# Embedding-bag MLP: Pool index split and row gathers ordered by semaphores instead of drains, with the dense hidden layer moved inside the pooled buffer

A Trainium2 kernel in raw Bass, reviewed for correctness before it was run.

## The reference

~~~python
import numpy as np
import jax
import jax.numpy as jnp
def _softmax(x, axis=-1):
    return jax.nn.softmax(x, axis=axis)
def _gelu(x):
    return jax.nn.gelu(x, approximate=True)
def _silu(x):
    return jax.nn.silu(x)
def _sigmoid(x):
    return jax.nn.sigmoid(x)
def _layernorm(x, axis=-1, eps=1e-05):
    m = jnp.mean(x, axis=axis, keepdims=True)
    v = jnp.var(x, axis=axis, keepdims=True)
    return (x - m) / jnp.sqrt(v + eps)
def _scatter_add(tgt, idx, src, axis=0):
    return tgt.at[idx].add(src)
def _segment_sum(src, seg, n):
    return jax.ops.segment_sum(src, seg, n)
kernel_name = 'mk_rec_standalone_d1_rec_r8_f362c4'
def setup_inputs(seed: int=0):
    np.random.seed(seed)
    _w = jnp.asarray
    def _rec_inputs():
        import jax
        import jax.numpy as jnp
        _rk = jax.random.key(seed)
        r_dense_features = -0.000520686 + 1.00062 * jax.random.normal(jax.random.fold_in(_rk, 1), (512, 512), jnp.float32)
        r_sparse_features = jax.random.randint(jax.random.fold_in(_rk, 2), (26, 512, 50), 0, 12500, jnp.int32)
        return (r_dense_features, r_sparse_features)
    r_dense_features, r_sparse_features = _rec_inputs()
    def _L0_rec_setup():
        import jax, jax.numpy as jnp
        import numpy as np
        NUM_TABLES = 26
        NUM_EMB = 12500
        EMB_DIM = 64
        DENSE_DIM = 512
        BATCH = 512
        BAG = 50
        HIDDEN_OUT = 512
        def _mlp(x, w1, b1, w2, b2):
            h = jax.nn.relu(x @ w1.T + b1)
            return jax.nn.relu(h @ w2.T + b2)
        key = jax.random.key(seed)
        ks = jax.random.split(key, 12)
        dense_features = jax.random.normal(ks[0], (BATCH, DENSE_DIM), dtype=jnp.float32)
        sparse_features = jax.random.randint(ks[1], (NUM_TABLES, BATCH, BAG), 0, NUM_EMB, dtype=jnp.int64)
        emb_tables = jax.random.normal(ks[2], (NUM_TABLES, NUM_EMB, EMB_DIM), dtype=jnp.float32) * 0.01
        d_w1 = jax.random.normal(ks[3], (DENSE_DIM, DENSE_DIM), dtype=jnp.float32) * (1.0 / np.sqrt(DENSE_DIM))
        d_b1 = jnp.zeros((DENSE_DIM,), dtype=jnp.float32)
        d_w2 = jax.random.normal(ks[4], (EMB_DIM, DENSE_DIM), dtype=jnp.float32) * (1.0 / np.sqrt(DENSE_DIM))
        d_b2 = jnp.zeros((EMB_DIM,), dtype=jnp.float32)
        feat_dim = EMB_DIM * NUM_TABLES + EMB_DIM
        o_w1 = jax.random.normal(ks[5], (HIDDEN_OUT, feat_dim), dtype=jnp.float32) * (1.0 / np.sqrt(feat_dim))
        o_b1 = jnp.zeros((HIDDEN_OUT,), dtype=jnp.float32)
        o_w2 = jax.random.normal(ks[6], (1, HIDDEN_OUT), dtype=jnp.float32) * (1.0 / np.sqrt(HIDDEN_OUT))
        o_b2 = jnp.zeros((1,), dtype=jnp.float32)
        return dict(dense_features=dense_features, sparse_features=sparse_features, emb_tables=emb_tables, d_w1=d_w1, d_b1=d_b1, d_w2=d_w2, d_b2=d_b2, o_w1=o_w1, o_b1=o_b1, o_w2=o_w2, o_b2=o_b2)
    _L0_rec_all = _L0_rec_setup()
    _L0_rec_in = {k: v for k, v in _L0_rec_all.items() if k in ('emb_tables', 'd_w1', 'd_b1', 'd_w2', 'd_b2', 'o_w1', 'o_b1', 'o_w2', 'o_b2')}
    del _L0_rec_all
    return {'r_dense_features': r_dense_features, 'r_sparse_features': r_sparse_features, 'L0_rec_emb_tables': _L0_rec_in['emb_tables'], 'L0_rec_d_w1': _L0_rec_in['d_w1'], 'L0_rec_d_b1': _L0_rec_in['d_b1'], 'L0_rec_d_w2': _L0_rec_in['d_w2'], 'L0_rec_d_b2': _L0_rec_in['d_b2'], 'L0_rec_o_w1': _L0_rec_in['o_w1'], 'L0_rec_o_b1': _L0_rec_in['o_b1'], 'L0_rec_o_w2': _L0_rec_in['o_w2'], 'L0_rec_o_b2': _L0_rec_in['o_b2']}
def reference(r_dense_features, r_sparse_features, L0_rec_emb_tables, L0_rec_d_w1, L0_rec_d_b1, L0_rec_d_w2, L0_rec_d_b2, L0_rec_o_w1, L0_rec_o_b1, L0_rec_o_w2, L0_rec_o_b2):
    import jax
    import jax.numpy as jnp
    def _L0_rec_ref(dense_features, sparse_features, emb_tables, d_w1, d_b1, d_w2, d_b2, o_w1, o_b1, o_w2, o_b2):
        import jax, jax.numpy as jnp
        import numpy as np
        NUM_TABLES = 26
        NUM_EMB = 12500
        EMB_DIM = 64
        DENSE_DIM = 512
        BATCH = 512
        BAG = 50
        HIDDEN_OUT = 512
        def _mlp(x, w1, b1, w2, b2):
            h = jax.nn.relu(x @ w1.T + b1)
            return jax.nn.relu(h @ w2.T + b2)
        dense_x = _mlp(dense_features, d_w1, d_b1, d_w2, d_b2)
        pooled = jax.vmap(lambda tbl, idx: jnp.take(tbl, idx, axis=0).sum(axis=1))(emb_tables, sparse_features)
        B = dense_features.shape[0]
        emb_x = jnp.transpose(pooled, (1, 0, 2)).reshape(B, -1)
        features = jnp.concatenate([dense_x, emb_x], axis=1)
        logits = _mlp(features, o_w1, o_b1, o_w2, o_b2)
        return logits
    y = _L0_rec_ref(r_dense_features, r_sparse_features, L0_rec_emb_tables, L0_rec_d_w1, L0_rec_d_b1, L0_rec_d_w2, L0_rec_d_b2, L0_rec_o_w1, L0_rec_o_b1, L0_rec_o_w2, L0_rec_o_b2)
    return y
_drawn_inputs = setup_inputs
def setup_inputs(seed=0):
    import zlib
    import numpy as np
    out = dict(_drawn_inputs(seed))
    spreads = {'L0_rec_d_b1': (0.0, 0.1), 'L0_rec_d_b2': (0.0, 0.1), 'L0_rec_o_b1': (0.0, 0.1)}
    factors = {}
    for name, (base, spread) in spreads.items():
        noise = np.random.default_rng([zlib.crc32(name.encode()), seed]).standard_normal(out[name].shape)
        drawn = base * np.exp(spread * noise) if base else spread * noise
        out[name] = jnp.asarray(drawn.astype(out[name].dtype))
    for name, factor in factors.items():
        out[name] = (out[name] * factor).astype(out[name].dtype)
    return out
~~~

## The kernel before

This version gave wrong values:

~~~text
output 0 (512, 1): relative error 1.011e+00 (under 2e-2 is asked for); farthest at (114, 0): 0.68245929479599 for 0.0846913605928421
~~~

~~~python
from contextlib import ExitStack
import concourse.bass as bass
from concourse import mybir
def embedding_bag_mlp_program(nc, dense_T, bag_index, gather_index, tables, d_w1T, d_b1, d_w2T, d_b2,
                              o_w1T, o_b1, o_w2T, o_b2, logits):
    fp32, bf16, i32 = mybir.dt.float32, mybir.dt.bfloat16, mybir.dt.int32
    ALU = mybir.AluOpType
    ACT = mybir.ActivationFunctionType
    AX = mybir.AxisListType
    P = 128
    ALL, V, E = tables.shape
    STEPS, G, _, GN = gather_index.shape
    T = ALL - G
    DD, B = dense_T.shape
    HID = o_w1T.shape[1]
    BAG = 50
    ROWS = -(-V // P)
    LAST = V - (P - 1) * ROWS
    HALF = P // 2
    SLOT = P
    NSLOT = B // SLOT
    PAIRS = SLOT // 2
    GROUP = 512 // ROWS
    CHUNK = 2 * GROUP
    GROUPS = [(q, min(GROUP, PAIRS - q)) for q in range(0, PAIRS, GROUP)]
    CHUNKS = [(q, min(CHUNK, PAIRS - q)) for q in range(0, PAIRS, CHUNK)]
    NC, NG = len(CHUNKS), len(GROUPS)
    AHEAD = 2
    PIECES = 7
    PW = ROWS // PIECES * E
    PIECE_AT = {(1, 1): 0, (1, 4): 1, (2, 0): 2, (2, 3): 3, (2, 5): 4, (3, 1): 5, (3, 4): 6}
    SUM_AT = {(1, 0): 0, (3, 0): 1}
    MAGIC = 1.5 * 2.0 ** 23
    KD, KH, KF = DD // P, HID // P, ALL * E // P
    GJ = GN // NSLOT
    assert ROWS % PIECES == 0 and T % 2 == 0 and NSLOT % 2 == 0 and NSLOT * NC % 2 == 0
    assert NSLOT * NG % 2 == 0 and BAG <= HALF
    assert G == 4 and STEPS * GJ == BAG and STEPS == T // 2 - 1
    ctx = ExitStack()
    with ctx:
        def sb(name, shape, dt):
            return ctx.enter_context(nc.sbuf_tensor(name, shape, dt))
        def pb(name, shape, dt=fp32):
            return ctx.enter_context(nc.psum_tensor(name, shape, dt))
        def sem(name):
            return ctx.enter_context(nc.semaphore(name))
        tab = [sb(f"table{i}", [P, ROWS * E], fp32) for i in range(2)]
        res = [sb(f"residual{i}", [P, ROWS * E], fp32) for i in range(2)]
        counts = [sb(f"counts{i}", [P, SLOT * ROWS], bf16) for i in range(2)]
        oh_hi = [sb(f"onehot_hi{i}", [P, CHUNK, P], bf16) for i in range(2)]
        oh_lo = [sb(f"onehot_lo{i}", [P, CHUNK, ROWS], bf16) for i in range(2)]
        pooled = sb("pooled", [P, NSLOT * ALL * E], fp32)
        idx = [sb(f"bag_index{i}", [P, B // 2], fp32) for i in range(2)]
        hi2 = [sb(f"hi_twice{i}", [P, B // 2, 2], bf16) for i in range(2)]
        lo2 = [sb(f"lo_twice{i}", [P, B // 2, 2], bf16) for i in range(2)]
        quot, hi_f = (sb(n, [P, B // 2], fp32) for n in ("quotient", "hi_float"))
        minus_mid = sb("minus_mid_row", [P, 1], fp32)
        g_raw = [sb(f"gather_index{i}", [P, GN], i32) for i in range(2)]
        g_row = [sb(f"gather_row{i}", [P, GN], i32) for i in range(2)]
        g_base = sb("gather_base", [P, G, GN], i32)
        g_buf = [sb(f"gathered_rows{i}", [P, NSLOT, GJ, E], fp32) for i in range(2)]
        g_sum = [sb(f"gathered_sum{i}", [P, NSLOT, E], fp32) for i in range(2)]
        ramp = sb("ramp", [P, P], bf16)
        ident = sb("ident", [P, P], fp32)
        part_sum = [sb(f"part_sum{i}", [P, E], fp32) for i in range(2)]
        dense_x = sb("dense_x", [E, B], fp32)
        b_d1 = sb("bias_d1", [P, KH], fp32)
        b_d2 = sb("bias_d2", [E, 1], fp32)
        b_o1 = sb("bias_o1", [P, KH], fp32)
        b_o2 = sb("bias_o2", [1, 1], fp32)
        w_o2 = sb("weight_o2", [P, KH], fp32)
        out_row = hi_f[0:1, :], quot[0:1, :]
        parts = [x[:, :].bitcast(bf16) for x in tab]
        parts_h = [x.rearrange("p (w h) -> p w h", h=2) for x in parts]
        res_h = [x[:, :].bitcast(bf16).rearrange("p (w h) -> p w h", h=2) for x in res]
        pooled_s = pooled[:, :].rearrange("p (s f) -> p s f", s=NSLOT)
        xT = res[1][:, 0:KD * B].rearrange("p (k n) -> p k n", k=KD)
        w_d1 = res[1][:, KD * B:KD * (B + HID)].rearrange("p (k n) -> p k n", k=KD)
        w_d2 = res[1][:, KD * (B + HID):KD * (B + HID) + KH * E].rearrange("p (k n) -> p k n", k=KH)
        h_d = pooled[:, 0:KH * B].rearrange("p (k n) -> p k n", k=KH)
        KW = (ROWS * E) // HID
        w_a = tab[0][:, 0:KW * HID].rearrange("p (k n) -> p k n", k=KW)
        w_b = res[0][:, 0:(KF - KW) * HID].rearrange("p (k n) -> p k n", k=KF - KW)
        w_dense = res[0][0:E, (KF - KW) * HID:(KF - KW + 1) * HID]
        h_o = res[1][:, 0:KH * B].rearrange("p (k n) -> p k n", k=KH)
        KC = (KF + 1) // 2
        feat = [counts[k // KC][:, :].bitcast(fp32)[:, (k % KC) * B:(k % KC + 1) * B] for k in range(KF)]
        w_feat = [w_a[:, k, :] if k < KW else w_b[:, k - KW, :] for k in range(KF)]
        ps_cnt = [pb(f"ps_counts{i}", [P, 2, 512]) for i in range(2)]
        ps_acc = [pb(f"ps_pooled{i}", [P, 512]) for i in range(2)]
        ps_mlp = [pb(f"ps_mlp{i}", [P, 512]) for i in range(2)]
        constants = sem("constants")
        tails_zero = sem("tails_zero")
        table_loaded = [sem(f"table_loaded{i}") for i in range(2)]
        index_loaded = [sem(f"index_loaded{i}") for i in range(2)]
        index_split = sem("index_split")
        onehot_ready = sem("onehot_ready")
        group_ready = sem("group_ready")
        counts_ready = sem("counts_ready")
        residual_ready = sem("residual_ready")
        parts_ready = sem("parts_ready")
        slot_done = sem("slot_done")
        reduced = sem("reduced")
        acc_free = sem("acc_free")
        g_loaded = [sem(f"gather_index_loaded{i}") for i in range(2)]
        gathered = [sem(f"gathered{i}") for i in range(2)]
        g_summed = sem("gather_summed")
        g_zero = sem("gather_zero")
        dense_loaded = sem("dense_loaded")
        weights_loaded = sem("weights_loaded")
        mlp_ready = sem("mlp_ready")
        mlp_used = sem("mlp_used")
        feat_ready = sem("feat_ready")
        feat_used = [sem(f"feat_used{i}") for i in range(2)]
        out_stored = sem("out_stored")
        GT, CT = NSLOT * NG, NSLOT * NC
        LOADS = 3 * 16
        LOOPS = T // 2 - 1
        def groups_before(s, c):
            return s * NG + min(2 * c, NG)
        block = ctx.enter_context(nc.Block())
        @block.sync
        def _(sp):
            def load_table(t, i):
                for p0, p1 in ((0, 112), (112, P - 1)):
                    sp.dma_start(tab[i][p0:p1, :],
                                 tables[t, p0 * ROWS:p1 * ROWS, :].rearrange("(p r) e -> p (r e)", r=ROWS)
                                 ).then_inc(table_loaded[i], 16)
                sp.dma_start(tab[i][P - 1:P, 0:LAST * E],
                             tables[t, (P - 1) * ROWS:V, :].rearrange("(p r) e -> p (r e)", p=1)
                             ).then_inc(table_loaded[i], 16)
            sp.wait_ge(tails_zero, 2)
            load_table(0, 0)
            with nc.allow_non_contiguous_dma(reason="bias columns, once"):
                for dst, src in ((xT, dense_T.rearrange("(k p) n -> p k n", p=P)),
                                 (w_d1, d_w1T.rearrange("(k p) n -> p k n", p=P)),
                                 (w_d2, d_w2T.rearrange("(k p) n -> p k n", p=P)),
                                 (b_d1[:, :], d_b1.rearrange("(k p) -> p k", p=P)),
                                 (b_d2[:, :], d_b2.rearrange("(p n) -> p n", n=1)),
                                 (b_o1[:, :], o_b1.rearrange("(k p) -> p k", p=P)),
                                 (b_o2[:, :], o_b2.rearrange("(p n) -> p n", n=1)),
                                 (w_o2[:, :], o_w2T.rearrange("(k p) n -> p (k n)", p=P))):
                    sp.dma_start(dst, src).then_inc(dense_loaded, 16)
            load_table(1, 1)
            with sp.Fori(0, LOOPS) as u:
                sp.wait_ge(slot_done, u * (2 * NSLOT) + NSLOT)
                load_table(u * 2 + 2, 0)
                sp.wait_ge(slot_done, u * (2 * NSLOT) + 2 * NSLOT)
                load_table(u * 2 + 3, 1)
            sp.wait_ge(slot_done, (T - 1) * NSLOT)
            for dst, src in ((w_a, o_w1T[E:E + KW * P, :].rearrange("(k p) n -> p k n", p=P)),
                             (w_b, o_w1T[E + KW * P:, :].rearrange("(k p) n -> p k n", p=P)),
                             (w_dense, o_w1T[0:E, :])):
                sp.dma_start(dst, src).then_inc(weights_loaded, 16)
            sp.wait_ge(mlp_used, 2 * KH + 3)
            for h in range(2):
                sp.dma_start(logits[h * (B // 2):(h + 1) * (B // 2), :].rearrange("b n -> n b"), out_row[h]
                             ).then_inc(out_stored, 16)
            sp.wait_ge(out_stored, 32)
        @block.gpsimd
        def _(pool):
            nc.gpsimd.iota(ramp[:, :], pattern=[[1, P]], base=0, channel_multiplier=0,
                           allow_small_or_imprecise_dtypes=True).then_inc(constants, 1)
            nc.gpsimd.memset(ident[:, :], 0.0).then_inc(constants, 1)
            pool.wait_ge(constants, 2)
            nc.gpsimd.affine_select(out=ident[:, :], in_=ident[:, :], compare_op=ALU.not_equal, fill=1.0,
                                    base=0, pattern=[[-1, P]], channel_multiplier=1).then_inc(constants, 1)
            nc.gpsimd.memset(minus_mid[:, :], -(ROWS - 1) / 2.0)
            nc.gpsimd.iota(g_base[:, :, :], pattern=[[V, G], [0, GN]], base=T * V, channel_multiplier=0)
            pool.drain()
            def load_index(t, i):
                pool.dma_start(idx[i][:, :], bag_index[t, :, :]).then_inc(index_loaded[i], 16)
            def split_index(t, i, turn, load):
                two = [P, B // 2, 2]
                pool.wait_ge(index_loaded[i], turn * 16 + 16)
                nc.gpsimd.tensor_tensor(quot[:, :], idx[i][:, :], minus_mid[:, :].broadcast_to([P, B // 2]), ALU.add)
                pool.drain()
                nc.gpsimd.tensor_scalar(hi_f[:, :], quot[:, :], 1.0 / ROWS, MAGIC, ALU.mult, ALU.add)
                pool.drain()
                nc.gpsimd.tensor_scalar(quot[:, :], hi_f[:, :], -MAGIC, 1.0, ALU.add, ALU.mult)
                pool.drain()
                nc.gpsimd.tensor_scalar(hi_f[:, :], quot[:, :], -float(ROWS), 0.0, ALU.mult, ALU.add)
                pool.drain()
                if not (isinstance(t, int) and t < 2):
                    pool.wait_ge(onehot_ready, t * CT - CT)
                nc.gpsimd.tensor_tensor(lo2[i][:, :, :], idx[i][:, :].unsqueeze(2).broadcast_to(two),
                                        hi_f[:, :].unsqueeze(2).broadcast_to(two), ALU.add
                                        ).then_inc(index_split, 1)
                nc.gpsimd.tensor_copy(hi2[i][:, :, :], quot[:, :].unsqueeze(2).broadcast_to(two)
                                      ).then_inc(index_split, 1)
                pool.drain()
                if load:
                    load_index(t + 2, i)
            def load_gather_index(step, g):
                pool.dma_start(g_raw[g % 2][:, :], gather_index[step, g, :, :]).then_inc(g_loaded[g % 2], 16)
            def gather(step, g, load):
                h = g % 2
                n = step * G + g
                pool.wait_ge(g_loaded[h], step * (8 * G) + (g // 2 + 1) * 16)
                if g >= 2 or not isinstance(step, int) or step >= 1:
                    pool.wait_ge(g_summed, n - 1)
                nc.gpsimd.tensor_tensor(g_row[h][:, :], g_raw[h][:, :], g_base[:, g, :], ALU.add)
                pool.drain()
                if load:
                    load_gather_index(*((step, g + 2) if g < 2 else (step + 1, g - 2)))
                for x in range(GN):
                    s_, j = divmod(x, GJ)
                    nc.gpsimd.indirect_dma_start(g_buf[h][:, s_, j, :], None, tables.rearrange("t v e -> (t v) e"),
                                                 bass.IndirectOffsetOnAxis(g_row[h][:, x:x + 1], 0)
                                                 ).then_inc(gathered[h], 16)
            load_index(0, 0)
            load_index(1, 1)
            load_gather_index(0, 0)
            load_gather_index(0, 1)
            split_index(0, 0, 0, True)
            split_index(1, 1, 0, True)
            gather(0, 0, True)
            def beside(u, last):
                for i in range(2):
                    gather(u, 2 * i + 1, not (last and i == 1))
                    if i == 0:
                        gather(u, 2, not last)
                    elif not last:
                        gather(u + 1, 0, True)
                    split_index(u * 2 + i + 2, i, u + 1, not last)
            with pool.Fori(0, STEPS - 1) as u:
                beside(u, False)
            beside(STEPS - 1, True)
        @block.vector
        def _(dve):
            def onehots(t, i, n):
                k, c = divmod(n, NC)
                q0, m = CHUNKS[c]
                if n == 0:
                    dve.wait_ge(index_split, t * 2 + 2)
                if n >= 2 or not isinstance(t, int) or t >= 1:
                    dve.wait_ge(group_ready, t * GT + groups_before(*divmod(n - 1, NC)))
                col = k * PAIRS + q0
                for dst, src, w in ((oh_hi[n % 2], hi2[i], P), (oh_lo[n % 2], lo2[i], ROWS)):
                    shape = [P, m, w // 2, 2]
                    last = nc.vector.tensor_tensor(
                        dst[:, 0:m, :].rearrange("p m (w two) -> p m w two", two=2),
                        src[:, col:col + m, :].unsqueeze(2).broadcast_to(shape),
                        ramp[:, 0:w].rearrange("p (w two) -> p w two", two=2).unsqueeze(1).broadcast_to(shape),
                        ALU.is_equal)
                last.then_inc(onehot_ready, 1)
            def residual(t, i, x, turn):
                if x == 0:
                    dve.wait_ge(table_loaded[i], turn * LOADS + LOADS)
                w = slice(x * PW, (x + 1) * PW)
                nc.vector.tensor_tensor(res[i][:, w], tab[i][:, w], parts_h[i][:, w, 1], ALU.subtract
                                        ).then_inc(residual_ready, 1)
            def last_part(t, i, x):
                w = slice(x * PW, (x + 1) * PW)
                dve.wait_ge(residual_ready, t * PIECES + x + 1)
                nc.vector.tensor_tensor(parts_h[i][:, w, 0], res[i][:, w], res_h[i][:, w, 1], ALU.subtract
                                        ).then_inc(parts_ready, 1)
            def pool_slot(t, k):
                s = t * NSLOT + k
                acc = ps_acc[k % 2]
                dve.wait_ge(slot_done, s + 1)
                nc.vector.tensor_reduce(part_sum[k % 2][:, :], acc[:, 0:2 * E].rearrange("p (e h) -> p e h", h=2),
                                        AX.X, ALU.add).then_inc(reduced, 1)
                dve.wait_ge(reduced, s + 1)
                nc.vector.tensor_tensor(pooled_s[:, k, bass.ds(t * E, E)], part_sum[k % 2][:, :], acc[:, 2 * E:3 * E],
                                        ALU.add).then_inc(acc_free, 1)
            def sum_gathered(step, g):
                h = g % 2
                n = step * G + g
                f = slice((T + g) * E, (T + g + 1) * E)
                dve.wait_ge(gathered[h], step * (8 * G * GN) + (g // 2 + 1) * (16 * GN))
                nc.vector.tensor_reduce(g_sum[h][:, :, :], g_buf[h][:, :, :, :].rearrange("p s j e -> p s e j"),
                                        AX.X, ALU.add).then_inc(g_summed, 1)
                dve.wait_ge(g_summed, n + 1)
                nc.vector.tensor_tensor(pooled_s[:, :, f], pooled_s[:, :, f], g_sum[h][:, :, :], ALU.add)
            def table(t, i, turn_next, last, step):
                for k in range(NSLOT):
                    for p in range(NC):
                        if step is not None and (k, p) in SUM_AT:
                            sum_gathered(step, 2 * i + SUM_AT[k, p])
                        n = (k + 1) * NC + AHEAD + p
                        x = None if last else PIECE_AT.get((k, p))
                        if x is not None:
                            residual(t + 1, 1 - i, x, turn_next)
                        if n < CT:
                            onehots(t, i, n)
                        elif not last:
                            onehots(t + 1, 1 - i, n - CT)
                        if x is not None:
                            last_part(t + 1, 1 - i, x)
                    pool_slot(t, k)
            nc.vector.memset(part_sum[0][:, :], 0.0).then_inc(acc_free, 2)
            for i in range(2):
                nc.vector.memset(tab[i][96:P, LAST * E:], 0.0).then_inc(tails_zero, 1)
            nc.vector.memset(pooled_s[:, :, T * E:], 0.0).then_inc(g_zero, 1)
            dve.wait_ge(g_zero, 1)
            dve.wait_ge(constants, 1)
            for n in range(NC + AHEAD):
                onehots(0, 0, n)
                if n >= AHEAD:
                    residual(0, 0, n - AHEAD, 0)
                    last_part(0, 0, n - AHEAD)
            dve.wait_ge(mlp_used, KH + 1)
            with dve.Fori(0, LOOPS) as u:
                table(u * 2, 0, u, False, u)
                table(u * 2 + 1, 1, u + 1, False, u)
            table(T - 2, 0, LOOPS, False, None)
            table(T - 1, 1, None, True, None)
            for k in range(1, KF, 2):
                dve.wait_ge(feat_ready, k + 1)
                nc.vector.tensor_copy(feat[k], ps_mlp[1][:, :]).then_inc(feat_used[1], 1)
        @block.scalar
        def _(act):
            def copy_counts(t, n):
                k, g = divmod(n, NG)
                q0, m = GROUPS[g]
                out = counts[k % 2][:, :].rearrange("p (h x) -> p h x", h=2)
                act.wait_ge(group_ready, t * GT + n + 1)
                nc.scalar.activation(out[:, :, q0 * ROWS:(q0 + m) * ROWS], ps_cnt[n % 2][:, :, 0:m * ROWS],
                                     ACT.Copy).then_inc(counts_ready, 1)
            def relu(dst, ps, bias, n):
                act.wait_ge(mlp_ready, n)
                nc.scalar.activation(dst, ps, ACT.Relu, bias=bias).then_inc(mlp_used, 1)
            def table(t, last):
                for n in range(NG, GT):
                    copy_counts(t, n)
                if not last:
                    for n in range(NG):
                        copy_counts(t + 1, n)
            for n in range(NG):
                copy_counts(0, n)
            act.wait_ge(dense_loaded, 8 * 16)
            for m in range(KH):
                relu(h_d[:, m, :], ps_mlp[m % 2][:, :], b_d1[:, m:m + 1], m + 1)
            relu(dense_x[:, :], ps_mlp[KH % 2][0:E, :], b_d2[:, :], KH + 1)
            with act.Fori(0, LOOPS) as u:
                table(u * 2, False)
                table(u * 2 + 1, False)
            table(T - 2, False)
            table(T - 1, True)
            for k in range(0, KF, 2):
                act.wait_ge(feat_ready, k + 1)
                nc.scalar.activation(feat[k], ps_mlp[0][:, :], ACT.Copy).then_inc(feat_used[0], 1)
            for m in range(KH):
                relu(h_o[:, m, :], ps_mlp[m % 2][:, :], b_o1[:, m:m + 1], KH + 1 + m + 1)
            for h in range(2):
                relu(out_row[h], ps_mlp[KH % 2][0:1, h * (B // 2):(h + 1) * (B // 2)], b_o2[:, :], 2 * KH + 2)
        @block.tensor
        def _(pe):
            def count_group(t, n):
                k, g = divmod(n, NG)
                q0, m = GROUPS[g]
                c = g // 2
                ch = k * NC + c
                pe.wait_ge(onehot_ready, t * CT + ch + 1)
                if n >= 2 or not isinstance(t, int) or t >= 1:
                    pe.wait_ge(counts_ready, t * GT + n - 1)
                for q in range(m):
                    for h in range(2):
                        j = slice(h * HALF, h * HALF + BAG)
                        x = q0 + q - CHUNKS[c][0]
                        last = nc.tensor.matmul(ps_cnt[n % 2][:, h, q * ROWS:(q + 1) * ROWS],
                                                oh_hi[ch % 2][j, x, :], oh_lo[ch % 2][j, x, :],
                                                start=True, stop=True)
                last.then_inc(group_ready, 1)
            def accumulate(t, i, k, l0, l1):
                acc = ps_acc[k % 2]
                cnt = counts[k % 2][:, :].rearrange("p (b l) -> p b l", l=ROWS)
                if l0 == 0:
                    if k == 0:
                        pe.wait_ge(parts_ready, t * PIECES + PIECES)
                    pe.wait_ge(counts_ready, t * GT + (k + 1) * NG)
                    pe.wait_ge(acc_free, t * NSLOT + k + 1)
                for l in range(l0, l1):
                    e = slice(l * E, (l + 1) * E)
                    nc.tensor.matmul(acc[:, 0:2 * E], cnt[:, :, l], parts[i][:, 2 * l * E:2 * (l + 1) * E],
                                     start=(l == 0), stop=(l == ROWS - 1), skip_group_check=True)
                    last = nc.tensor.matmul(acc[:, 2 * E:3 * E], cnt[:, :, l], res_h[i][:, e, 1],
                                            start=False, stop=(l == ROWS - 1), skip_group_check=True)
                if l1 == ROWS:
                    last.then_inc(slot_done, 1)
            def table(t, i, last):
                for k in range(NSLOT):
                    for g in range(NG):
                        n = (k + 1) * NG + g
                        if n < GT:
                            count_group(t, n)
                        elif not last:
                            count_group(t + 1, n - GT)
                        accumulate(t, i, k, g * ROWS // NG, (g + 1) * ROWS // NG)
            def layer(ps, lhs, rhs, n):
                if n >= 3:
                    pe.wait_ge(mlp_used, n - 2)
                for k, (a, b) in enumerate(zip(lhs, rhs)):
                    last = nc.tensor.matmul(ps, a, b, start=(k == 0), stop=(k == len(lhs) - 1))
                last.then_inc(mlp_ready, 1)
            for n in range(NG):
                count_group(0, n)
            pe.wait_ge(dense_loaded, 8 * 16)
            for m in range(KH):
                layer(ps_mlp[m % 2][:, :], [w_d1[:, k, m * P:(m + 1) * P] for k in range(KD)],
                      [xT[:, k, :] for k in range(KD)], m + 1)
            pe.wait_ge(mlp_used, KH)
            layer(ps_mlp[KH % 2][0:E, :], [w_d2[:, k, :] for k in range(KH)],
                  [h_d[:, k, :] for k in range(KH)], KH + 1)
            with pe.Fori(0, LOOPS) as u:
                table(u * 2, 0, False)
                table(u * 2 + 1, 1, False)
            table(T - 2, 0, False)
            table(T - 1, 1, True)
            pe.wait_ge(acc_free, T * NSLOT + 2)
            pe.wait_ge(constants, 3)
            pe.wait_ge(mlp_used, KH + 1)
            for k in range(KF):
                if k >= 2:
                    pe.wait_ge(feat_used[k % 2], k // 2)
                for s in range(NSLOT):
                    last = nc.tensor.transpose(ps_mlp[k % 2][:, s * P:(s + 1) * P],
                                               pooled_s[:, s, k * P:(k + 1) * P], ident[:, :])
                last.then_inc(feat_ready, 1)
            pe.wait_ge(weights_loaded, 3 * 16)
            pe.wait_ge(feat_used[0], (KF + 1) // 2)
            pe.wait_ge(feat_used[1], KF // 2)
            for m in range(KH):
                c = slice(m * P, (m + 1) * P)
                layer(ps_mlp[m % 2][:, :], [w_dense[:, c]] + [w[:, c] for w in w_feat],
                      [dense_x[:, :]] + feat, KH + 1 + m + 1)
            pe.wait_ge(mlp_used, 2 * KH + 1)
            layer(ps_mlp[KH % 2][0:1, :], [w_o2[:, k:k + 1] for k in range(KH)],
                  [h_o[:, k, :] for k in range(KH)], 2 * KH + 2)
def kernel(r_dense_features, r_sparse_features, L0_rec_emb_tables, L0_rec_d_w1, L0_rec_d_b1, L0_rec_d_w2,
           L0_rec_d_b2, L0_rec_o_w1, L0_rec_o_b1, L0_rec_o_w2, L0_rec_o_b2):
    import concourse.bacc as bacc
    import numpy as np
    from concourse.bass_utils import run_bass_kernel_spmd
    a = np.asarray
    sparse = a(r_sparse_features)
    tables, batch, bag = sparse.shape
    by_pair = sparse.reshape(tables, batch // 128, 2, 64, bag).transpose(0, 2, 4, 1, 3)
    by_pair = np.pad(by_pair, ((0, 0), (0, 0), (0, 64 - bag), (0, 0), (0, 0)))
    gathered, steps = 4, 10
    by_step = sparse[tables - gathered:].reshape(gathered, batch // 128, 128, steps, bag // steps)
    by_step = by_step.transpose(3, 0, 2, 1, 4).reshape(steps, gathered, 128, -1)
    arrays = {
        "dense_T": a(r_dense_features).T,
        "bag_index": by_pair.reshape(tables, 128, batch // 2),
        "gather_index": by_step,
        "tables": a(L0_rec_emb_tables),
        "d_w1T": a(L0_rec_d_w1).T,
        "d_b1": a(L0_rec_d_b1),
        "d_w2T": a(L0_rec_d_w2).T,
        "d_b2": a(L0_rec_d_b2),
        "o_w1T": a(L0_rec_o_w1).T,
        "o_b1": a(L0_rec_o_b1),
        "o_w2T": a(L0_rec_o_w2).T,
        "o_b2": a(L0_rec_o_b2),
    }
    arrays = {n: np.ascontiguousarray(x) for n, x in arrays.items()}
    nc = bacc.Bacc("TRN2", target_bir_lowering=False, num_devices=1)
    args = [nc.dram_tensor(n, x.shape, mybir.dt.from_np(x.dtype), kind="ExternalInput").ap()
            for n, x in arrays.items()]
    out = nc.dram_tensor("logits", (batch, 1), mybir.dt.float32, kind="ExternalOutput").ap()
    embedding_bag_mlp_program(nc, *args, out)
    r = run_bass_kernel_spmd(nc, [arrays], core_ids=[0])
    return r.results[0]["logits"]
~~~

## The change

The dense MLP's hidden activations now occupy the first 512 columns of each pooled slot, so the zeroed accumulator columns of the four gathered tables stay untouched. On the Pool engine, the index split becomes single-operation steps against constant columns, each ordered by `index_steps`. Gather rows are computed one batch ahead into four `g_row` buffers and released by `rows_ready` and `g_free`. Pool can then issue its indirect DMAs without draining.

~~~diff
--- before.py
+++ after.py
@@ -53,11 +53,11 @@
         idx = [sb(f"bag_index{i}", [P, B // 2], fp32) for i in range(2)]
         hi2 = [sb(f"hi_twice{i}", [P, B // 2, 2], bf16) for i in range(2)]
         lo2 = [sb(f"lo_twice{i}", [P, B // 2, 2], bf16) for i in range(2)]
         quot, hi_f = (sb(n, [P, B // 2], fp32) for n in ("quotient", "hi_float"))
-        minus_mid = sb("minus_mid_row", [P, 1], fp32)
+        step_const = sb("step_constants", [P, 5], fp32)
         g_raw = [sb(f"gather_index{i}", [P, GN], i32) for i in range(2)]
-        g_row = [sb(f"gather_row{i}", [P, GN], i32) for i in range(2)]
+        g_row = [sb(f"gather_row{i}", [P, GN], i32) for i in range(G)]
         g_base = sb("gather_base", [P, G, GN], i32)
         g_buf = [sb(f"gathered_rows{i}", [P, NSLOT, GJ, E], fp32) for i in range(2)]
         g_sum = [sb(f"gathered_sum{i}", [P, NSLOT, E], fp32) for i in range(2)]
         ramp = sb("ramp", [P, P], bf16)
@@ -76,9 +76,9 @@
         pooled_s = pooled[:, :].rearrange("p (s f) -> p s f", s=NSLOT)
         xT = res[1][:, 0:KD * B].rearrange("p (k n) -> p k n", k=KD)
         w_d1 = res[1][:, KD * B:KD * (B + HID)].rearrange("p (k n) -> p k n", k=KD)
         w_d2 = res[1][:, KD * (B + HID):KD * (B + HID) + KH * E].rearrange("p (k n) -> p k n", k=KH)
-        h_d = pooled[:, 0:KH * B].rearrange("p (k n) -> p k n", k=KH)
+        h_d = pooled_s[:, 0:KH, 0:B]
         KW = (ROWS * E) // HID
         w_a = tab[0][:, 0:KW * HID].rearrange("p (k n) -> p k n", k=KW)
         w_b = res[0][:, 0:(KF - KW) * HID].rearrange("p (k n) -> p k n", k=KF - KW)
         w_dense = res[0][0:E, (KF - KW) * HID:(KF - KW + 1) * HID]
@@ -92,8 +92,9 @@
         constants = sem("constants")
         tails_zero = sem("tails_zero")
         table_loaded = [sem(f"table_loaded{i}") for i in range(2)]
         index_loaded = [sem(f"index_loaded{i}") for i in range(2)]
+        index_steps = sem("index_steps")
         index_split = sem("index_split")
         onehot_ready = sem("onehot_ready")
         group_ready = sem("group_ready")
         counts_ready = sem("counts_ready")
@@ -103,9 +104,10 @@
         reduced = sem("reduced")
         acc_free = sem("acc_free")
         g_loaded = [sem(f"gather_index_loaded{i}") for i in range(2)]
         gathered = [sem(f"gathered{i}") for i in range(2)]
-        g_summed = sem("gather_summed")
+        rows_ready = sem("rows_ready")
+        g_free = sem("gather_buffer_free")
         g_zero = sem("gather_zero")
         dense_loaded = sem("dense_loaded")
         weights_loaded = sem("weights_loaded")
         mlp_ready = sem("mlp_ready")
@@ -164,66 +166,81 @@
             nc.gpsimd.memset(ident[:, :], 0.0).then_inc(constants, 1)
             pool.wait_ge(constants, 2)
             nc.gpsimd.affine_select(out=ident[:, :], in_=ident[:, :], compare_op=ALU.not_equal, fill=1.0,
                                     base=0, pattern=[[-1, P]], channel_multiplier=1).then_inc(constants, 1)
-            nc.gpsimd.memset(minus_mid[:, :], -(ROWS - 1) / 2.0)
+            for c, v in enumerate((-(ROWS - 1) / 2.0, 1.0 / ROWS, MAGIC, -MAGIC, -float(ROWS))):
+                nc.gpsimd.memset(step_const[:, c:c + 1], v)
             nc.gpsimd.iota(g_base[:, :, :], pattern=[[V, G], [0, GN]], base=T * V, channel_multiplier=0)
             pool.drain()
             def load_index(t, i):
                 pool.dma_start(idx[i][:, :], bag_index[t, :, :]).then_inc(index_loaded[i], 16)
-            def split_index(t, i, turn, load):
-                two = [P, B // 2, 2]
+            def split_index(t, i, turn):
+                one, two = [P, B // 2], [P, B // 2, 2]
                 pool.wait_ge(index_loaded[i], turn * 16 + 16)
-                nc.gpsimd.tensor_tensor(quot[:, :], idx[i][:, :], minus_mid[:, :].broadcast_to([P, B // 2]), ALU.add)
-                pool.drain()
-                nc.gpsimd.tensor_scalar(hi_f[:, :], quot[:, :], 1.0 / ROWS, MAGIC, ALU.mult, ALU.add)
-                pool.drain()
-                nc.gpsimd.tensor_scalar(quot[:, :], hi_f[:, :], -MAGIC, 1.0, ALU.add, ALU.mult)
-                pool.drain()
-                nc.gpsimd.tensor_scalar(hi_f[:, :], quot[:, :], -float(ROWS), 0.0, ALU.mult, ALU.add)
-                pool.drain()
+                if not (isinstance(t, int) and t < 1):
+                    pool.wait_ge(index_split, t * 2)
+                src, n = idx[i], t * 5
+                for c, (dst, op) in enumerate(((quot, ALU.add), (hi_f, ALU.mult), (quot, ALU.add),
+                                               (hi_f, ALU.add), (quot, ALU.mult))):
+                    if c > 0:
+                        pool.wait_ge(index_steps, n + c)
+                    nc.gpsimd.tensor_tensor(dst[:, :], src[:, :], step_const[:, c:c + 1].broadcast_to(one), op
+                                            ).then_inc(index_steps, 1)
+                    src = dst
                 if not (isinstance(t, int) and t < 2):
                     pool.wait_ge(onehot_ready, t * CT - CT)
+                pool.wait_ge(index_steps, n + 5)
                 nc.gpsimd.tensor_tensor(lo2[i][:, :, :], idx[i][:, :].unsqueeze(2).broadcast_to(two),
-                                        hi_f[:, :].unsqueeze(2).broadcast_to(two), ALU.add
+                                        quot[:, :].unsqueeze(2).broadcast_to(two), ALU.add
                                         ).then_inc(index_split, 1)
-                nc.gpsimd.tensor_copy(hi2[i][:, :, :], quot[:, :].unsqueeze(2).broadcast_to(two)
+                nc.gpsimd.tensor_copy(hi2[i][:, :, :], hi_f[:, :].unsqueeze(2).broadcast_to(two)
                                       ).then_inc(index_split, 1)
-                pool.drain()
-                if load:
-                    load_index(t + 2, i)
             def load_gather_index(step, g):
                 pool.dma_start(g_raw[g % 2][:, :], gather_index[step, g, :, :]).then_inc(g_loaded[g % 2], 16)
-            def gather(step, g, load):
+            def rows(step, g, tables_split):
+                step, g = (step, g) if g < G else (step + 1, g - G)
+                n = step * G + g
+                if tables_split is not None:
+                    pool.wait_ge(index_split, tables_split * 2)
+                if not (isinstance(step, int) and n == 0):
+                    pool.wait_ge(rows_ready, n)
+                    pool.wait_ge(g_free, n)
+                pool.wait_ge(g_loaded[g % 2], step * (8 * G) + (g // 2 + 1) * 16)
+                nc.gpsimd.tensor_tensor(g_row[g][:, :], g_raw[g % 2][:, :], g_base[:, g, :], ALU.add
+                                        ).then_inc(rows_ready, 1)
+            def gather(step, g):
                 h = g % 2
-                n = step * G + g
-                pool.wait_ge(g_loaded[h], step * (8 * G) + (g // 2 + 1) * 16)
-                if g >= 2 or not isinstance(step, int) or step >= 1:
-                    pool.wait_ge(g_summed, n - 1)
-                nc.gpsimd.tensor_tensor(g_row[h][:, :], g_raw[h][:, :], g_base[:, g, :], ALU.add)
-                pool.drain()
-                if load:
-                    load_gather_index(*((step, g + 2) if g < 2 else (step + 1, g - 2)))
                 for x in range(GN):
                     s_, j = divmod(x, GJ)
                     nc.gpsimd.indirect_dma_start(g_buf[h][:, s_, j, :], None, tables.rearrange("t v e -> (t v) e"),
-                                                 bass.IndirectOffsetOnAxis(g_row[h][:, x:x + 1], 0)
+                                                 bass.IndirectOffsetOnAxis(g_row[g][:, x:x + 1], 0)
                                                  ).then_inc(gathered[h], 16)
+            def batch(step, g, tables_split=None, index=None, left=G):
+                if g + 1 < left:
+                    rows(step, g + 1, tables_split)
+                else:
+                    pool.wait_ge(rows_ready, STEPS * G)
+                if g + 2 < left:
+                    load_gather_index(*((step, g + 2) if g + 2 < G else (step + 1, g + 2 - G)))
+                if index is not None:
+                    load_index(*index)
+                gather(step, g)
             load_index(0, 0)
             load_index(1, 1)
             load_gather_index(0, 0)
             load_gather_index(0, 1)
-            split_index(0, 0, 0, True)
-            split_index(1, 1, 0, True)
-            gather(0, 0, True)
+            split_index(0, 0, 0)
+            split_index(1, 1, 0)
+            rows(0, 0, 2)
+            batch(0, 0, 2, (2, 0), 2 * G)
             def beside(u, last):
+                left = G if last else 2 * G
                 for i in range(2):
-                    gather(u, 2 * i + 1, not (last and i == 1))
-                    if i == 0:
-                        gather(u, 2, not last)
-                    elif not last:
-                        gather(u + 1, 0, True)
-                    split_index(u * 2 + i + 2, i, u + 1, not last)
+                    t = u * 2 + i
+                    batch(u, 2 * i + 1, t + 2, None if last and i else (t + 3, 1 - i), left)
+                    if 2 * i + 2 < left:
+                        batch(*((u, 2) if i == 0 else (u + 1, 0)), left=left if i == 0 else G)
+                    split_index(t + 2, i, u + 1)
             with pool.Fori(0, STEPS - 1) as u:
                 beside(u, False)
             beside(STEPS - 1, True)
         @block.vector
@@ -269,10 +286,10 @@
                 n = step * G + g
                 f = slice((T + g) * E, (T + g + 1) * E)
                 dve.wait_ge(gathered[h], step * (8 * G * GN) + (g // 2 + 1) * (16 * GN))
                 nc.vector.tensor_reduce(g_sum[h][:, :, :], g_buf[h][:, :, :, :].rearrange("p s j e -> p s e j"),
-                                        AX.X, ALU.add).then_inc(g_summed, 1)
-                dve.wait_ge(g_summed, n + 1)
+                                        AX.X, ALU.add).then_inc(g_free, 1)
+                dve.wait_ge(g_free, n + 3)
                 nc.vector.tensor_tensor(pooled_s[:, :, f], pooled_s[:, :, f], g_sum[h][:, :, :], ALU.add)
             def table(t, i, turn_next, last, step):
                 for k in range(NSLOT):
                     for p in range(NC):
@@ -292,8 +309,9 @@
             nc.vector.memset(part_sum[0][:, :], 0.0).then_inc(acc_free, 2)
             for i in range(2):
                 nc.vector.memset(tab[i][96:P, LAST * E:], 0.0).then_inc(tails_zero, 1)
             nc.vector.memset(pooled_s[:, :, T * E:], 0.0).then_inc(g_zero, 1)
+            nc.vector.memset(part_sum[1][:, :], 0.0).then_inc(g_free, 2)
             dve.wait_ge(g_zero, 1)
             dve.wait_ge(constants, 1)
             for n in range(NC + AHEAD):
                 onehots(0, 0, n)
~~~

## The check

The check is the build for the chip, then a run in the instruction-level simulator with its race detector on. The run must end, and the outputs must be finite and agree with the reference within bounds. The ways it can end:

A. it passes
B. a data race: two accesses to the same memory (SBUF, PSUM or DRAM) that nothing orders, a PSUM bank conflict among them
C. a semaphore race: a wait that different increments can meet, or an increment or clear that is not ordered with a wait and can change what the wait sees
D. deadlock or hang: instructions wait on each other for ever, whether the build finds the cycle, the simulator stops, or the run times out
E. NaN or inf turns up in an output or on the way
F. wrong values: finite, but they differ from the reference by more than the check allows
G. a read of memory that was never written or still holds another tile's data, or an access out of bounds
H. the build refuses the kernel: no space, an operand or instruction that the hardware rules do not allow, or a check of the builder such as low-precision accumulation
I. the chip stops the program with an error

## The review, before the run

Sizes: T=22, G=4, GN=20, STEPS=10, NSLOT=4, NC=7, CT=28, NG=13, ROWS=98.

**Earlier wrong values.** `h_d` was `pooled[:, 0:2048]`. It covered slot 0's gathered columns 1408–1663, which DVE had zeroed. `h_d = pooled_s[:, 0:KH, 0:B]` uses columns 0–511 of each slot. DVE rewrites these only after `dve.wait_ge(mlp_used, KH + 1)`. Safe.

**Index split numerics.** The steps are idx−48.5, ×1/98, +MAGIC, −MAGIC, ×−98. The fraction stays within ±0.495, so rounding gives hi. `hi_f` holds hi and `quot` holds −98·hi. Both outputs, `hi2` and `lo2`, are exact in bf16. Safe.

**`quot`/`hi_f`.** `index_steps` rises 5 per table, and the waits `n + c` and `n + 5` match. Reuse waits for `index_split >= 2t`. Safe.

**`idx` reload.** `load_index(t + 3, 1 - i)` follows a `rows` call that waits for `index_split >= 2(t+2)`, so the last reader is done. Each DMA on `index_loaded` has been waited for before the next. Safe.

**`hi2`/`lo2`.** `onehot_ready >= (t-1)*28` covers table t−2. Safe.

**`g_raw`, `g_row`.** `g_loaded` gains 32 per step per half, as waited. `rows(n)` waits for `rows_ready >= n`, so `g_raw` is free to reload and the gather's offsets are written. Rewriting `g_row` four batches later follows a completed sum. `rows_ready` ends at 40. Safe.

**Constants.** `step_const` and `g_base` are followed by `pool.drain()`. Safe.

**SBUF.** The total is about 210.9 kB per partition, under 208 KiB. Growth is under 200 bytes.

**Deadlock.** `g_free` starts at 2, so rows 1 and 2 pass. Row 3 needs sum 0, and gather 0 is already issued. Later trips follow the same pattern. No cycle found.

**`g_buf`, the doubtful place.** DMAs of `gather(step, g)` write `g_buf[g % 2]`; DVE's `sum_gathered` two batches earlier reads it. `gather` itself has no wait. Protection comes only from `pool.wait_ge(g_free, n)` inside the next batch's `rows`. With `g_free` = 2 + completed sums, the `rows(n+1)` call in front of gather n proves that sums 0..n−2 are done. That is exactly enough while the call is made.

In the final trip, `beside(STEPS - 1, True)` calls `batch(9, 3, 21, None, 4)`. Here `g + 1 < left` is 4 < 4, so `rows` is skipped. The else branch waits only for `rows_ready >= 40`, which is Pool's own progress. Gather 39 writes `g_buf[1]`, filled by gather 37 and read by sum 37. That read is finished only at `g_free >= 40`. The last wait made was `rows(9, 3)` with `g_free >= 39`, which proves sums 0..36.

Other waits in between do not help. `split_index(20, ...)` waits for `onehot_ready >= 532`. DVE reaches that at table 18, (k,p) = (2,4), where n = 21+2+4 = 27. Sum 37 comes at (3,0) of the same table, after two more chunks and `pool_slot(18, 2)`. Pool needs only the two output operations of split 20 before it issues gather 39. The DMA can therefore really arrive before DVE reads.

Pool has also never observed completion of gather 37. The Trainium skill (DMA: Bandwidth & Descriptors) says DMAs through one queue are not ordered by it, so the two gathers' writes are unordered as well.

A second consequence is on `gathered[1]`. Sum 37 waits for 9·640+320 = 6080, while gather 39 may already be incrementing the same semaphore. That is a semaphore race of the same origin. The memory write precedes its increment, so the data race is the likelier first report. Without a detector, some rows of table 23 would be replaced by rows of table 25.

Least trusted: the else branch of `batch`, which needs `pool.wait_ge(g_free, STEPS * G)`.

A 6%, B 67%, C 15%, D 2%, E 1%, F 4%, G 1%, H 3%, I 1%
Forecast: B.

## The result

The version failed with a data race.

~~~text
RaceCondition: Single-core race (core 0)
WRITE(gathered_rows1) without proper synchronization with prior op WRITE(gathered_rows1) that updates gathered1 to 5776, but this WRITE only waited on gathered1 >= 5760. Both are SDMA packets (numbered per (queue, engine) ring, over the whole run, in the order their producers registered them): prior is packets on SWDGE queue 0 (qPoolDynamic) engines 0,1,2,3,4,5,6,7,8,9,10,11,12,13,14,15 (#802 on engine 0); current is packets on SWDGE queue 0 (qPoolDynamic) engines 0,1,2,3,4,5,6,7,8,9,10,11,12,13,14,15 (#842 on engine 0): same ring (engine 0), but no packet from #802 up to (not including) #842  [cut]
Prior Instruction I-646 :  PL DMACopy out=[dt.float32@gathered_rows1_set:[[1280, 128], [1, 64]]] in=[dt.float32@tables_set:[[64, 325000], [1, 64]], dt.int32@gather_row1_set:[[20, 128], [1, 1]], R[Pool_last_index_644]] queue=qPoolDynamic mode=Copy oob_is_err=True cce_op=AluOpType.bypass single_packet=False ant_dge_precooked=False  update:S[gathered1]+=16
Current Instruction I-786 :  PL DMACopy out=[dt.float32@gathered_rows1_set:[[1280, 128], [1, 64]]] in=[dt.float32@tables_set:[[64, 325000], [1, 64]], dt.int32@gather_row3_set:[[20, 128], [1, 1]], R[Pool_last_index_784]] queue=qPoolDynamic mode=Copy oob_is_err=True cce_op=AluOpType.bypass single_packet=False ant_dge_precooked=False  update:S[gathered1]+=16
~~~

## The repair

A later version passed the same check. Against the failing version:

~~~diff
--- before.py
+++ after.py
@@ -219,6 +219,7 @@
                     rows(step, g + 1, tables_split)
                 else:
                     pool.wait_ge(rows_ready, STEPS * G)
+                    pool.wait_ge(g_free, STEPS * G)
                 if g + 2 < left:
                     load_gather_index(*((step, g + 2) if g + 2 < G else (step + 1, g + 2 - G)))
                 if index is not None:
~~~

## Why

The fault is in `batch`, in the branch taken when no further batch of rows follows:

`pool.wait_ge(rows_ready, STEPS * G)`

After the change, `gather` has no wait of its own. Before it, every gather after the first waited in its own body: `pool.wait_ge(g_summed, n - 1)`. That wait moved into `rows` as `pool.wait_ge(g_free, n)`, and `rows` runs one batch ahead.

`g_free` starts at 2, from the memset of `part_sum[1]`, and each sum adds 1. So `rows(n + 1)` in front of gather n waits for `g_free >= n + 1`, which means sums 0 to n−2 are done. Gather n overwrites the buffer that sum n−2 reads, so this is exactly the cover required, but only where `rows(n + 1)` is called.

It is missing once, in `beside(STEPS - 1, True)`. With `left` = 4, the call for i = 1 is a batch with step 9 and g = 3, so gather 39, and `g + 1 < left` is false. The else branch waits for `rows_ready >= 40`, which only Pool raises. The last `g_free` wait before it is the one in `rows(9, 3)`, for 39, which proves sums 0 to 36.

The message's numbers fit this. One gather issues 20 DMAs of 16, so it adds 320 to its semaphore.
- Odd gathers 1 to 35 are 18 gathers, and 18 × 320 = 5760. Sum 35 waits for this: 8 × 640 + 2 × 320.
- The first DMA of gather 37 raises `gathered1` to 5776. It is the prior write, with `gather_row1` as its offsets.
- The current write uses `gather_row3`, so it belongs to g = 3.
- Packets #802 and #842 are 40 apart, which is the 20 DMAs of gather 37 plus the 20 of gather 38 if each puts one packet on engine 0. No index load lies between them.

Pool's strongest knowledge about `gathered1` came through sum 35, so 5760 is exactly what the checker credits. Completion of gather 37 becomes known only through sum 37, which waits for 9 × 640 + 320 = 6080.

The wait in `split_index(20, ...)` does not close the gap. It asks for `onehot_ready >= 532`, which DVE reaches in table 18 at (k, p) = (2, 4). Sum 37 comes later, at (3, 0).

The repair adds `pool.wait_ge(g_free, STEPS * G)` to the same branch. Reaching 40 means that the reduction of sum 37 is complete, and DVE had waited for all of gather 37 before it. One line therefore orders the write against the earlier writes, and also against DVE's read of `gathered_rows1`. It keeps gather 39 from raising `gathered1` while sum 37 still waits on it. This is a cure, not a silencing. It adds no cycle: sum 37 needs gather 37, which Pool has already issued.

No other line differs, so the index split, `index_steps`, the four `g_row` buffers and `h_d` play no part in the race. The repaired version gives right values, so the earlier wrong values are gone too. Overlap of the old `h_d` with the zeroed columns 1408 to 1663 of slot 0 explains them, but no run isolates that edit.

The message is cut, and the checker names a write against a write. The race of gather 39's writes with sum 37's read follows from the code and was not reported in the part shown.

## On a chip

It could do harm: gather 39 may land in `gathered_rows1` before DVE has summed gather 37, so that sums for table 23 would take rows of table 25 with no error raised. This rests on the code and on the Trainium skill (DMA: Bandwidth & Descriptors), which says that DMAs on one queue are not ordered in their writes and that only the completion semaphore orders them. Whether the timing on a chip would actually let them overlap is not run.

## The review in hindsight

The forecast was right, and so was the place. The deciding step was to ask what `gather` itself waits for, find "`gather` itself has no wait", and then look for a batch in which the covering call to `rows` is not made. Working out `4 < 4` in the last call led straight to the else branch, and the count `g_free >= 39` against the required 40 settled it.

It also tested the one other wait that could have helped, `onehot_ready >= 532`, and placed it before sum 37 in DVE's order.

The review put the conflict of gather 39's write with DVE's read first, and the unordered writes of gathers 37 and 39 second. The tool reported the second pair. Both have the same missing wait. The line it asked for, `pool.wait_ge(g_free, STEPS * G)`, is the repair word for word.

## What to carry to other kernels

When a wait is moved out of an operation into a helper that runs one step ahead, check the last step, where the helper has nothing left to prepare and is skipped. Count what the final use has actually observed: here 39, where 40 was required. A wait on a semaphore that only the waiting engine raises proves no more about another engine's reads than that engine's earlier waits did. Two DMAs on one queue that write the same bytes also require the first one's completion to be known before the second is issued.
